# A change to a kernel

A Trainium2 kernel in raw Bass. Each change is traced through the code before it is run; then its result is given, and at the end why.

## The inputs

From the reference program:

~~~python
kernel_name = 'mk_seq_postln_d1_jaxref_r4_b59cee'
_drawn_inputs = setup_inputs
def setup_inputs(seed: int=0):
    np.random.seed(seed)
    _w = jnp.asarray
    def _L0_attn_setup():
        import jax, jax.numpy as jnp
        import numpy as np
        IN_FEATURES = 512
        HEAD_NUM = 64
        D = IN_FEATURES // HEAD_NUM
        SCALE = float(np.sqrt(D))
        key = jax.random.key(seed)
        ks = jax.random.split(key, 9)
        F = IN_FEATURES
        x = jax.random.normal(ks[0], (4, 256, F), dtype=jnp.float32)
        w = lambda k: jax.random.normal(k, (F, F), dtype=jnp.float32) * 0.02
        b = lambda k: jax.random.normal(k, (F,), dtype=jnp.float32) * 0.01
        return {'x': x, 'Wq': w(ks[1]), 'bq': b(ks[2]), 'Wk': w(ks[3]), 'bk': b(ks[4]), 'Wv': w(ks[5]), 'bv': b(ks[6]), 'Wo': w(ks[7]), 'bo': b(ks[8])}
    _L0_attn_in = _L0_attn_setup()
    def _L0_ffn_setup():
        import jax, jax.numpy as jnp
        import numpy as np
        TOPK = 6
        CAP = 256
        ROUTE_SCALE = 1.0
        key = jax.random.key(seed)
        k = jax.random.split(key, 6)
        B, T, C = (2, 512, 512)
        E, H, HS = (64, 64, 128)
        std = 0.01
        return {'x': jax.random.normal(k[0], (B, T, C), jnp.float32), 'w_gate': jax.random.normal(k[1], (C, E), jnp.float32) * std, 'w_shared_up': jax.random.normal(k[2], (C, 2 * HS), jnp.float32) * std, 'w_shared_down': jax.random.normal(k[3], (HS, C), jnp.float32) * std, 'w_up': jax.random.normal(k[4], (E, C, 2 * H), jnp.float32) * std, 'w_down': jax.random.normal(k[5], (E, H, C), jnp.float32) * std}
    _L0_ffn_in = _L0_ffn_setup()
    _d = {'L0_attn_x': _L0_attn_in['x'], 'L0_attn_Wq': _L0_attn_in['Wq'], 'L0_attn_bq': _L0_attn_in['bq'], 'L0_attn_Wk': _L0_attn_in['Wk'], 'L0_attn_bk': _L0_attn_in['bk'], 'L0_attn_Wv': _L0_attn_in['Wv'], 'L0_attn_bv': _L0_attn_in['bv'], 'L0_attn_Wo': _L0_attn_in['Wo'], 'L0_attn_bo': _L0_attn_in['bo'], 'L0_ffn_w_gate': _L0_ffn_in['w_gate'], 'L0_ffn_w_shared_up': _L0_ffn_in['w_shared_up'], 'L0_ffn_w_shared_down': _L0_ffn_in['w_shared_down'], 'L0_ffn_w_up': _L0_ffn_in['w_up'], 'L0_ffn_w_down': _L0_ffn_in['w_down']}
    _x0 = _d['L0_attn_x']
    _d['L0_attn_x'] = jax.random.normal(jax.random.fold_in(jax.random.key(seed), 1), (1, 2048, 512), dtype=_x0.dtype)
    del _x0
    return _d
def setup_inputs(seed=0):
    import zlib
    import numpy as np
    out = dict(_drawn_inputs(seed))
    spreads = {}
    factors = {'L0_attn_Wq': 8.0,
     'L0_attn_bq': 8.0,
     'L0_attn_Wk': 8.0,
     'L0_attn_bk': 8.0,
     'L0_attn_Wv': 7.693,
     'L0_attn_bv': 8.0,
     'L0_attn_Wo': 6.288,
     'L0_attn_bo': 5.907,
     'L0_ffn_w_gate': 8.0,
     'L0_ffn_w_shared_up': 8.0,
     'L0_ffn_w_shared_down': 8.0,
     'L0_ffn_w_up': 8.0,
     'L0_ffn_w_down': 8.0}
    for name, (base, spread) in spreads.items():
        noise = np.random.default_rng([zlib.crc32(name.encode()), seed]).standard_normal(out[name].shape)
        drawn = base * np.exp(spread * noise) if base else spread * noise
        out[name] = jnp.asarray(drawn.astype(out[name].dtype))
    for name, factor in factors.items():
        out[name] = (out[name] * factor).astype(out[name].dtype)
    return out
~~~

## The kernel

This version passes the check below. Parts that the changes do not touch are left out, as marked.

~~~python
from contextlib import ExitStack
import numpy as np
import concourse.bass as bass
from concourse import mybir
F32 = mybir.dt.float32
F32R = mybir.dt.float32r
BF16 = mybir.dt.bfloat16
U32 = mybir.dt.uint32
ALU = mybir.AluOpType
ACT = mybir.ActivationFunctionType
AX = mybir.AxisListType
P = 128
BANK = 512
# ... lines 14 to 24 left out
def build(nc, x, x_t, Wq, bq, Wk, bk, Wv, bv, Wo, bo, w_gate, w_sup, w_sdown, w_up, w_down, out):
    _, T, C = x.shape
    D = 64
    H = C // D
    SCALE = float(np.sqrt(8.0))
    E = w_gate.shape[2]
    HE = w_down.shape[1]
    HS = w_sdown.shape[0]
    KC = C // P
    TOPK, CAP, EPS = 6, 256, 1e-5
# ... lines 35 to 37 left out
    NCH = T // QC
# ... lines 39 to 44 left out
    ctx = ExitStack()
    with ctx:
        def sb(name, shape, dt=F32, stack=ctx):
            return stack.enter_context(nc.sbuf_tensor(name, shape, dt))
        def sem(name):
            return ctx.enter_context(nc.semaphore(name))
        def hbm(name, shape, dt=F32):
            return nc.dram_tensor(name, shape, dt).ap()
        q_hbm = hbm("q_hbm", (H // 2, 2, P, T))
        x1_hbm = hbm("x1_hbm", (T, C))
        disp_hbm = hbm("disp_hbm", (E * CAP, WITH))
# ... lines 56 to 58 left out
        pv_acc = ctx.enter_context(nc.psum_tensor("pv_acc", [P, BANK], F32))
        misc = ctx.enter_context(nc.psum_tensor("misc", [P, BANK], F32))
# ... lines 61 to 65 left out
        code_of = sb("code_of", [P, E], U32)
        att = ExitStack()
        rows_first = ExitStack()
# ... lines 69 to 71 left out
        rows_first.close()
        k_stack = sb("k_stack", [P, H, T], F32R, att)
        early = ExitStack()
        w_raw = [None] + [sb(f"w_raw{i}", [P, KC, C], F32, early) for i in (1, 2)]
        raw_k = ExitStack()
        w_raw[0] = sb("w_raw0", [P, KC, C], F32, raw_k)
        raw_k.close()
        q_hi = [sb("q_hi0", [P, 2 * BANK], F32R, early)]
        q_lo = [sb("q_lo0", [P, 2 * BANK], F32R, early)]
        q_hi.append(sb("q_hi1", [P, 2 * BANK], F32R, early))
        q_lo.append(sb("q_lo1", [P, 2 * BANK], F32R, early))
        x_lo = sb("x_lo", [P, NT, KC, P], F32R, early)
        early.close()
        v_pair = sb("v_pair", [P, NT, H, P], F32R, att)
        wo_sb = sb("wo_sb", [P, KC, C], F32, att)
        wg_sb = sb("wg_sb", [P, KC, E], F32, att)
        bo_all = sb("bo_all", [P, C], F32, att)
        before = sb("before", [P, P], BF16, att)
        ones_bf = sb("ones_bf", [P, P], BF16, att)
        iota_e = sb("iota_e", [P, E], F32, att)
        count_so_far = sb("count_so_far", [P, E], BF16, att)
# ... lines 93 to 95 left out
        pro = ExitStack()
# ... lines 97 to 99 left out
        v_rows = ExitStack()
        v_gap = sb("v_gap", [P, 2, C], F32, v_rows)
        v_plain = [sb(f"v_plain{i}", [P, 2, C], F32, v_rows) for i in range(2)]
        v_rows.close()
# ... lines 104 to 106 left out
        pro.close()
# ... lines 108 to 119 left out
        class Routing:
            def __init__(self, name):
# ... lines 122 to 125 left out
                self.score = sb(f"score{name}", [P, E], F32, att)
                self.top = sb(f"top{name}", [P, 8], F32, att)
                self.top_i = sb(f"top_i{name}", [P, 8], U32, att)
                self.picked = sb(f"picked{name}", [P, E], BF16, att)
            def over_turned(self, x1_t):
                self.x1_t = x1_t
                self.onehot = x1_t[:, 0:TOPK * E // P, :].rearrange("p a b -> p (a b)").rearrange(
                    "p (k e) -> p k e", e=E)
# ... lines 134 to 136 left out
        att.close()
        NB, NY, NU = 8, 4, 4
        late = ExitStack()
        rows_all = sb("rows_all", [P, NB, 2, WITH])
        rows = [rows_all[:, i, :, :] for i in range(NB)]
        sup_w = sb("sup_w", [P, KC, 2 * HS])
        sdown_w = sb("sdown_w", [HS, C])
        sup_hi = sb("sup_hi", [P, KC, 2 * HS], F32R)
        sup_lo = sb("sup_lo", [P, KC, 2 * HS], F32R)
        up_pairs = [sb(f"up_pair{i}", [P, 2, KC, 2 * HE]) for i in range(NB // 2 - 1)]
        routings[1].over_turned(sb("x1_t_late", [P, KC, P], F32, late))
        late.close()
        up_pairs.append(sb(f"up_pair{NB // 2 - 1}", [P, 2, KC, 2 * HE]))
        rows_hi = [sb(f"rows_hi{i}", [P, KC, CAP], F32R) for i in range(2)]
        rows_lo = [sb(f"rows_lo{i}", [P, KC, CAP], F32R) for i in range(2)]
        gate_e = [sb(f"gate_e{i}", [P, CAP]) for i in range(2)]
        gate_g = [sb(f"gate_g{i}", [P, CAP]) for i in range(2)]
        hid = [sb(f"hid{i}", [P, CAP]) for i in range(2)]
        base = sb("base", [P, NT, C])
        moe = ExitStack()
        down_w = [sb(f"down_w{i}", [2 * HE, C], F32, moe) for i in range(NB // 2)]
        y_out = [sb(f"y_out{i}", [P, 2, C], F32, moe) for i in range(NY)]
        up_hi = [sb(f"up_hi{i}", [P, KC, 2 * HE], F32R, moe) for i in range(NU)]
        up_lo = [sb(f"up_lo{i}", [P, KC, 2 * HE], F32R, moe) for i in range(NU)]
        row_at = sb("row_at", [P, 2 * E], U32, moe)
        hit = [sb(f"hit{i}", [P, 2, 2, TOPK], U32, moe) for i in range(2)]
        NP, ND = 13, 6
        rows_hi.append(sb("rows_hi2", [P, KC, CAP], F32R, moe))
        rows_lo.append(sb("rows_lo2", [P, KC, CAP], F32R, moe))
        up_pairs += [sb(f"up_pair{i}", [P, 2, KC, 2 * HE], F32, moe) for i in range(NB // 2, NP - 2)]
        down_w += [sb(f"down_w{i}", [2 * HE, C], F32, moe) for i in range(NB // 2, ND)]
        up_pairs += [sb(f"up_pair{i}", [P, 2, KC, 2 * HE], F32, moe) for i in range(NP - 2, NP)]
        moe.close()
        NG, BY_PE = 7, 3
        got = [sb(f"got{i}", [P, TOPK, C]) for i in range(NG)]
        f_stats = hid[0][:, 0:12].rearrange("p (t n) -> p t n", t=2)
        f_mv = hid[0][:, 12:12 + 2 * NT].rearrange("p (t n) -> p t n", n=2)
        f_rstd, f_shift = (hid[0][:, 44 + i * NT:44 + (i + 1) * NT] for i in range(2))
        g_const, g_lo, g_vlo, g_join, g_bias, g_root, g_count = (sem(f"pool_{n}") for n in (
# ... lines 176 to 180 left out
        p_flip, p_up, p_down = (sem(f"pe_{n}") for n in ("rows_turned", "up", "down"))
# ... lines 182 to 184 left out
        a_suphi, a_rhi, a_uphi, a_gate, a_y = (sem(f"act_{n}") for n in ("sup_hi", "rows_hi", "up_hi", "gate", "y"))
# ... lines 186 to 190 left out
        v_suplo, v_rlo, v_gate, v_hid, v_base, v_y = (sem(f"dve_{n}") for n in (
            "sup_lo", "rows_lo", "gate", "hid", "base", "y"))
# ... lines 193 to 196 left out
        d_bias, d_bv, d_once, d_wo, d_zero, d_sup = (sem(f"dma_{n}") for n in (
            "bias", "bv", "once", "wo", "zero", "sup"))
        d_qst, d_q = [sem(f"dma_q_store{i}") for i in range(2)], [sem(f"dma_q{i}") for i in range(2)]
# ... lines 200 to 206 stand in the diff
        d_down = [sem(f"dma_down{b}") for b in range(ND)]
        d_yzero, d_fill = sem("dma_y_zero"), sem("dma_zero_block")
# ... lines 209 to 214 left out
        NS = NT // 2
        V_LATE = 2
# ... lines 217 to 231 stand in the diff
        for s in range(LAST + LAG):
            takes += ([("turn", s - LAG)] if s >= LAG else []) + ([("scores", s)] if s < LAST else [])
            takes += [("v", NS - V_LATE + s)] if s < V_LATE else []
        for n in range(-LEAD, NI + 1):
# ... lines 236 to 239 left out
        for kind in ("flip", "up", "down"):
            takes += [(kind, NI + d) for d in range(DEFER)]
# ... lines 242 to 244 left out
        def wait_bank(e, take, bank):
# ... lines 246 to 256 left out
            elif kind == "turn" and bank == 0:
# ... lines 258 to 262 left out
            elif kind == "flip":
                e.wait_ge(v_rlo, n + 1)
            elif kind == "up":
                e.wait_ge(v_hid, n + 1)
            elif n < SH or n >= NI:
                e.wait_ge(v_base, n + 1 if n < SH else n - E + 1)
# ... lines 269 to 280 left out
        def y_made(e, g, t):
            if t or g % 2:
                e.wait_ge(a_y, g + 1)
            else:
# ... lines 285 to 294 stand in the diff
            if n >= SH + NY:
                e.wait_ge(d_y[n % NY], 32 * ((n - SH) // NY))
        def y_pair(n):
            return n + 1 if n == NI - 2 else SH + 2 * ((n - SH) // 2) + 2
        def x_piece(i):
            return (0, slice(i, i + 1)) if i < KC else (i - KC + 1, slice(0, KC))
        def w_piece(i):
            return (0, slice(i, i + 1)) if i < KC else (i - KC + 1, slice(0, KC))
# ... lines 303 to 311 left out
        AHEAD, K_ROUTE, END = NB - 1, 16, NCH - 1
# ... lines 313 to 343 left out
        def bank_of(c, j):
            return pv_acc if c == END and j else misc
        def after(n, part):
            return 3 * (n + LEAD) + part
        def split_at(n):
            g = n if n < NU else n + NU - SH if n >= SH else -1
            return range(g, g + 1) if 0 <= g < E else range(0)
        def group_of(n):
            return n if n < SH - 1 else NS - 1 if n == SH - 1 else n - NI + SH - 1
        def rows_of_item(n):
            return group_of(n) if n < SH else n - NI if n >= NI else (n - SH) % NB
        def rows_in(e, n):
            b = rows_of_item(n)
            g = E + b if n >= NI else n - SH if n >= SH else -NB
# ... lines 358 to 367 left out
        def load_rows(e, n):
            b = rows_of_item(n)
            if n >= NI:
                rows_free(e, b, E + b)
# ... lines 372 to 410 left out
        def load_down(e, pair):
# ... lines 412 to 416 left out
            else:
                e.wait_ge(p_down, y_pair(SH + 2 * (pair - ND)))
# ... lines 419 to 437 left out
        def sync(e):
# ... lines 439 to 465 left out
            for n in range(8):
                pair, g = divmod(n, 2)
                e.wait_ge(v_qlo, n + 1)
                for part, src in ((0, q_hi[g]), (1, q_lo[g])):
                    e.dma_start(q_hbm[pair, part, :, g * 2 * BANK:(g + 1) * 2 * BANK],
# ... lines 471 to 473 left out
            def load_q(m):
                c, h = divmod(m, H)
# ... lines 476 to 478 left out
                for half in (slice(0, D), slice(D, P)):
# ... lines 480 to 519 left out
            for s in range(LAST + LAG + 2):
# ... lines 521 to 523 left out
                mv, uv = divmod(s - LAG - 1, STEPS)
                if mv >= 0 and uv == STEPS - 1:
                    e.wait_ge(v_scaled, mv + 1)
                    e.dma_start(moved[0:D, :], scaled[D:P, :]).then_inc(d_moved, 16)
                    if mv % H == H - 1 and mv // H < END:
                        jobs.append(chunk_end(mv // H))
                mj, uj = divmod(s - LAG - 2, STEPS)
# ... lines 531 to 541 left out
                elif 2 * STEPS <= s < 2 * STEPS + E - Z_EARLY:
                    zero_disp(range(Z_EARLY + s - 2 * STEPS, Z_EARLY + s - 2 * STEPS + 1))
                elif s % 4 == 0 and E <= s < E + 4 * NZ:
                    e.dma_start(y_pieces[(s - E) // 4], zero_hbm[:, 0:2 * C]).then_inc(d_yzero, 16)
# ... lines 546 to 550 left out
            for pair in range(NB // 2, ND):
# ... lines 552 to 556 left out
            for n in range(SH - 2, NI):
                while loaded < NI and loaded <= n + (AHEAD if loaded < SH + NB else NB + 1):
                    load_rows(e, loaded)
                    loaded += 1
                for pair in range(ups, min(E // 2, (n + 2 * NP - SH + 4) // 2)):
# ... lines 562 to 568 stand in the diff
            e.wait_ge(d_yzero, 16 * NZ)
            for b in range(NY):
                e.wait_ge(d_y[b], 32 * (E // NY))
            for u in range(NT):
# ... lines 573 to 576 left out
                else:
                    for i in range(PIECES):
                        two = slice(2 * i, 2 * i + 2)
# ... lines 580 to 583 left out
        def gpsimd(e):
# ... lines 585 to 591 left out
            e.iota(iota_e[:, :], [[1, E]], base=0, channel_multiplier=0, allow_small_or_imprecise_dtypes=True)
            e.iota(code_row[:, :, :], [[P * TOPK, NT], [1, TOPK]], base=CODE_0, channel_multiplier=TOPK,
                   allow_small_or_imprecise_dtypes=True)
            e.iota(code_of[:, :], [[CODE_E, E]], base=CODE_0, channel_multiplier=0)
# ... lines 596 to 599 left out
            for g in range(NS):
                e.wait_ge(a_vhi, 2 * g + 2)
                src = v_plain[g % 2][:, 0, :].rearrange("p (h c) -> p h c", h=H)
                e.tensor_tensor(v_pair[:, 2 * g, :, D:P], src, v_pair[:, 2 * g, :, 0:D].bitcast(F32),
                                ALU.subtract).then_inc(g_vlo, 1)
# ... lines 605 to 616 left out
            def scatter(c, j, k):
                if k == 0:
                    e.wait_ge(v_code, 2 * c + j + 1)
                e.indirect_dma_start(
                    disp_hbm, bass.IndirectOffsetOnAxis(scat[j][:, k:k + 1], 0), sent_of_chunk(c, j), None,
                    bounds_check=E * CAP - 1, oob_is_err=False).then_inc(d_scat[j], 16)
            def chunk_end(c):
# ... lines 624 to 632 left out
                if c == 0:
                    e.wait_ge(d_zero, 16 * E)
# ... lines 635 to 663 left out
            for s in range(LAST + LAG + 2):
                r = s - LAG
                if 0 <= r < LAST and r % 2:
                    m, u = divmod(r, STEPS)
                    e.wait_ge(a_copy, r // 2 + 1)
                    e.tensor_tensor(p_lo[1][:, 2:4, :], prob[:, m % 2, :, (4 * u + 2) * P:(4 * u + 4) * P],
                                    p_hi[1][:, 2:4, :].bitcast(F32), ALU.subtract).then_inc(g_lo, 1)
                side_step(jobs)
                mv, uv = divmod(s - LAG - 1, STEPS)
                if mv >= 0 and uv == STEPS - 1 and mv % H == H - 1 and mv // H < END:
                    jobs.append(chunk_end(mv // H))
# ... lines 675 to 692 left out
            for n in range(-LEAD, NI + 1):
                for g in split_at(n):
                    if not low_by_dve(g):
# ... lines 696 to 698 left out
                        e.tensor_tensor(up_lo[g % NU][:, :, :], up_w(g),
                                        up_hi[g % NU][:, :, :].bitcast(F32), ALU.subtract).then_inc(g_wlo, 1)
# ... lines 701 to 725 left out
        def scalar(e):
# ... lines 727 to 742 left out
            for n in range(8):
# ... lines 744 to 747 left out
                for odd in range(2):
                    hi = slice(odd * D, (odd + 1) * D)
                    e.activation(k_stack[hi, 2 * pair + odd, g * 2 * BANK:(g + 1) * 2 * BANK],
                                 slot_of_take("k", n)[hi, :], ACT.Identity,
                                 bias=bias_k[hi, pair:pair + 1]).then_inc(a_khi, 1)
# ... lines 753 to 782 left out
            def raise_score(c, j):
                e.wait_ge(p_gate, 2 * c + j + 1)
                e.activation(routing_of(c, j).score[:, :], bank_of(c, j)[:, 0:E], ACT.Exp,
# ... lines 786 to 807 left out
            for s in range(LAST + LAG + 2):
                r = s - LAG
                m, u = divmod(r, STEPS)
                if 0 <= r < LAST:
# ... lines 812 to 815 left out
                    for half in range(2):
                        two = slice(2 * half, 2 * half + 2)
# ... lines 818 to 823 left out
                mv, uv = divmod(s - LAG - 1, STEPS)
                if mv >= 0 and uv == STEPS - 1 and mv % H == H - 1 and mv // H < END:
                    jobs.append(chunk_end(mv // H))
# ... lines 827 to 830 left out
                if 3 <= s < LAST + 3:
                    me, ue = divmod(s - 3, STEPS)
                    half, j = divmod(ue, QT)
# ... lines 834 to 838 left out
                if 0 <= r < LAST and u == 3:
# ... lines 840 to 842 left out
                    e.activation(scaled[:, :], misc[:, 0:QC], ACT.Copy).then_inc(a_spread, 1)
            attention_over(e)
            jobs = [last_end(END)]
            for n in range(-LEAD, NI + 1):
                for f in flips_at(n):
# ... lines 848 to 850 left out
                    e.activation(rows_hi[f % LEAD][:, :, :],
# ... lines 852 to 860 left out
                if 0 <= i < NI:
# ... lines 862 to 868 left out
                    else:
                        e.activation(gate_e[o][0:width, :], gate, ACT.Silu).then_inc(a_gate, 1)
                side_step(jobs)
# ... lines 872 to 878 stand in the diff
                side_step(jobs)
            for d in range(DEFER):
                e.wait_ge(p_flip, NI + d + 1)
                e.wait_ge(p_up, NI)
                e.activation(rows_hi[d][:, :, :],
                             slot_of_take("flip", NI + d)[:, :].rearrange("p (k q) -> p k q", k=KC),
                             ACT.Copy).then_inc(a_rhi, 1)
            for i in range(NI, NI + DEFER):
                width, gate = up_parts(i)[:2]
                e.wait_ge(p_up, i + 1)
                e.wait_ge(v_hid, i - 1)
# ... lines 890 to 912 left out
        def diag(u, k):
            return rows[DEFER + u % 2][:, 0, k * P:(k + 1) * P]
        def comb(u):
            return slots[u // 2 % 3][:, (u % 2) * BANK:(u % 2 + 1) * BANK]
        def up_parts(n):
# ... lines 918 to 925 stand in the diff
                e.wait_ge(a_whi, i + 1)
                e.tensor_tensor(w_lo[m % 2][:, ks, :], w_raw[m][:, ks, :], w_hi[m % 2][:, ks, :].bitcast(F32),
                                ALU.subtract).then_inc(v_wlo, 1)
            def split_x(i):
                g, ks = x_piece(i)
                four = slice(4 * g, 4 * g + 4)
                e.wait_ge(a_xhi, i + 1)
                e.tensor_tensor(x_lo[:, four, ks, :].rearrange("p t k q -> p k t q"),
                                x_raw[g][:, ks, :].rearrange("p k (t q) -> p k t q", t=4),
                                x_hi[:, four, ks, :].bitcast(F32).rearrange("p t k q -> p k t q"),
                                ALU.subtract).then_inc(v_xlo, 1)
# ... lines 937 to 941 left out
            for n in range(8):
                g, pair = divmod(n, H // 2)
                tok = slice(g * 2 * BANK, (g + 1) * 2 * BANK)
                for odd in range(2):
                    h, hi, lo = 2 * pair + odd, slice(odd * D, (odd + 1) * D), slice((1 - odd) * D, (2 - odd) * D)
                    e.wait_ge(a_khi, 2 * n + odd + 1)
                    e.scalar_tensor_tensor(
                        out=k_stack[lo, h, tok], in0=slot_of_take("k", n)[hi, :], scalar=bias_k[hi, pair:pair + 1],
                        in1=k_stack[hi, h, tok].bitcast(F32), op0=ALU.add, op1=ALU.subtract).then_inc(v_klo, 1)
# ... lines 951 to 955 left out
            for n in range(8):
                pair, g = divmod(n, 2)
                e.wait_ge(a_qhi, n + 1)
                e.scalar_tensor_tensor(
                    out=q_lo[g][:, :], in0=slot_of_take("q", n)[:, :], scalar=bias_q[:, pair:pair + 1],
                    in1=q_hi[g][:, :].bitcast(F32), op0=ALU.add, op1=ALU.subtract).then_inc(v_qlo, 1)
# ... lines 962 to 970 left out
            def low_v(g):
                e.wait_ge(a_vhi, 2 * g + 2)
                e.tensor_tensor(v_pair[:, 2 * g + 1, :, D:P],
                                v_plain[g % 2][:, 1, :].rearrange("p (h c) -> p h c", h=H),
                                v_pair[:, 2 * g + 1, :, 0:D].bitcast(F32), ALU.subtract).then_inc(v_vlo, 1)
# ... lines 976 to 992 left out
            def normalize(c, j):
                e.wait_ge(g_root, 2 * c + j + 1)
                to = rows_of_chunk(c, j)
                e.tensor_scalar(to, to, mean_var[j][:, 0:1], rstd[j][:, 0:1],
                                ALU.subtract, ALU.mult).then_inc(v_norm, 1)
            def score_experts(c, j):
                own, done, at = routing_of(c, j), v_route[j], K_ROUTE * c
                e.wait_ge(a_score, 2 * c + j + 1)
                e.tensor_scalar(own.score[:, :], own.score[:, :], 1.0, None, ALU.add).then_inc(done, 1)
                e.wait_ge(done, at + 1)
                e.reciprocal(own.score[:, :], own.score[:, :]).then_inc(done, 1)
            def choose(c, j):
                own, done, at = routing_of(c, j), v_route[j], K_ROUTE * c
                e.wait_ge(done, at + 2)
                e.max(own.top[:, :], own.score[:, :]).then_inc(done, 1)
                e.wait_ge(done, at + 3)
                e.max_index(own.top_i[:, :], own.top[:, :], own.score[:, :]).then_inc(done, 1)
                e.wait_ge(done, at + 4)
                e.tensor_copy(own.top_f[:, :], own.top_i[:, 0:TOPK]).then_inc(done, 1)
            def mark(c, j):
                own, done, at = routing_of(c, j), v_route[j], K_ROUTE * c
                e.wait_ge(done, at + 5)
                e.wait_ge(p_gate, 2 * c + j + 1)
                e.tensor_tensor(
                    own.onehot[:, :, :], iota_e[:, :].unsqueeze(1).to_broadcast([P, TOPK, E]),
                    own.top_f[:, :].unsqueeze(2).to_broadcast([P, TOPK, E]), ALU.is_equal).then_inc(done, 1)
            def mark_any(c, j):
                own, done, at = routing_of(c, j), v_route[j], K_ROUTE * c
                e.wait_ge(done, at + 6)
# ... lines 1022 to 1029 left out
            def pick_rank(c, j):
                own, done = routing_of(c, j), v_route[j]
                e.wait_ge(p_rank, 2 * c + j + 1)
                e.tensor_tensor(own.onehot[:, :, :], own.onehot[:, :, :],
                                bank_of(c, j)[:, 0:E].unsqueeze(1).to_broadcast([P, TOPK, E]),
                                ALU.mult).then_inc(done, 1)
            def find_place(c, j):
                own, done, at = routing_of(c, j), v_route[j], K_ROUTE * c
                e.wait_ge(done, at + 8)
                e.tensor_reduce(own.place[:, :], own.onehot[:, :, :], AX.X, ALU.add).then_inc(done, 1)
            def find_slots(c, j):
                own, done, at = routing_of(c, j), v_route[j], K_ROUTE * c
                e.wait_ge(done, at + 9)
# ... lines 1043 to 1046 left out
                e.wait_ge(done, at + 11)
                e.wait_ge(d_scat[j], 16 * TOPK * c)
                e.tensor_tensor(scat[j][:, :], own.slot_f[:, :], own.over[:, :], ALU.add).then_inc(done, 1)
            def sum_top(c, j):
                own, done, at = routing_of(c, j), v_route[j], K_ROUTE * c
                e.tensor_reduce(own.top_sum[:, :], own.top[:, 0:TOPK], AX.X, ALU.add).then_inc(done, 1)
                e.wait_ge(done, at + 13)
                e.reciprocal(own.top_sum[:, :], own.top_sum[:, :]).then_inc(done, 1)
            def share(c, j):
                own, done, at = routing_of(c, j), v_route[j], K_ROUTE * c
                e.wait_ge(done, at + 14)
                e.tensor_scalar(own.top[:, 0:TOPK], own.top[:, 0:TOPK], own.top_sum[:, 0:1], None,
                                ALU.mult).then_inc(done, 1)
            def keep_weights(c, j):
                own = routing_of(c, j)
                e.wait_ge(v_route[j], K_ROUTE * c + 15)
                e.scalar_tensor_tensor(out=weight_of[:, 2 * c + j, :], in0=own.place[:, :], scalar=float(CAP),
                                       in1=own.top[:, 0:TOPK], op0=ALU.is_lt, op1=ALU.mult).then_inc(v_route[j], 1)
            def route(c, j, clock, start):
                for tick, part in ((6, score_experts), (8, choose), (10, mark), (12, mark_any), (15, pick_rank),
                                   (16, write_codes), (17, find_place), (19, find_slots), (21, sum_top), (23, share)):
                    yield from clock(start + tick)
                    part(c, j)
            def last_end(c):
# ... lines 1071 to 1077 left out
                for j, choice, slots in ((0, after(-1, 2), after(-1, 2)), (1, after(0, 1), after(0, 2))):
# ... lines 1079 to 1081 left out
                    for part in (score_experts, choose, mark, mark_any, write_codes):
                        part(c, j)
                    yield from to(slots)
                    for part in (pick_rank, find_place, find_slots):
                        part(c, j)
                yield from to(after(1, 1))
                for j in range(2):
                    for part in (sum_top, share, keep_weights):
                        part(c, j)
# ... lines 1091 to 1112 left out
            for s in range(LAST + LAG + 2):
                side_step(jobs)
                r = s - LAG
                m, u = divmod(r, STEPS)
                if 0 <= r < LAST:
                    b = u % 2
                    view = slot_of_take("turn", r)[:, :].rearrange("p (t q) -> p t q", t=4)
                    for half in range(2 - u % 2):
                        two = slice(2 * half, 2 * half + 2)
                        e.wait_ge(a_phi, 2 * r + half + 1)
                        e.tensor_tensor(p_lo[b][:, two, :], view[:, two, :], p_hi[b][:, two, :].bitcast(F32),
                                        ALU.subtract).then_inc(v_lo, 1)
                mv, uv = divmod(s - LAG - 1, STEPS)
                if mv >= 0 and uv == STEPS - 1:
# ... lines 1127 to 1130 left out
                    e.tensor_tensor(scaled[:, :], pv_acc[:, 0:QC], scaled[:, :], ALU.mult).then_inc(v_scaled, 1)
                    if mv % H == H - 1 and mv // H < END:
                        jobs.append(chunk_end(mv // H))
                if s == LAST + 5:
                    e.wait_ge(a_suphi, 1)
                    e.tensor_tensor(sup_lo[:, :, :], sup_w[:, :, :], sup_hi[:, :, :].bitcast(F32),
                                    ALU.subtract).then_inc(v_suplo, 1)
                if s < LAST:
                    ms, us = divmod(s, STEPS)
                    half, j = divmod(us, QT)
# ... lines 1141 to 1163 left out
            def add_base(n):
                group = group_of(n)
                e.wait_ge(p_down, n + 1)
# ... lines 1167 to 1171 left out
            for n in range(-LEAD, NI + 1):
                for f in flips_at(n):
                    e.wait_ge(a_rhi, f + 1)
# ... lines 1175 to 1181 stand in the diff
                                    code_of[:, 2 * pair:2 * pair + 2].unsqueeze(2).unsqueeze(3).to_broadcast(
                                        [P, 2, 2, TOPK]), ALU.bitwise_xor).then_inc(v_rowat, 1)
                    e.wait_ge(v_rowat, 2 * pair + 1)
# ... lines 1185 to 1189 left out
                if 0 <= i < NI:
# ... lines 1191 to 1200 left out
                    else:
                        e.tensor_tensor(target, gate_e[o][0:width, :], value, ALU.mult).then_inc(v_hid, 1)
                side_step(jobs)
# ... lines 1204 to 1210 stand in the diff
                for g in split_at(n):
                    if low_by_dve(g):
                        e.wait_ge(a_uphi, g + 1)
                        e.wait_ge(p_up, SH + g - NU + 1)
                        e.tensor_tensor(up_lo[g % NU][:, :, :], up_w(g),
                                        up_hi[g % NU][:, :, :].bitcast(F32), ALU.subtract).then_inc(v_uplo, 1)
                side_step(jobs)
            for d in range(DEFER):
                e.wait_ge(a_rhi, NI + d + 1)
                e.tensor_tensor(rows_lo[d][:, :, :],
                                slot_of_take("flip", NI + d)[:, :].rearrange("p (k q) -> p k q", k=KC),
                                rows_hi[d][:, :, :].bitcast(F32), ALU.subtract).then_inc(v_rlo, 1)
            for i in range(NI, NI + DEFER):
                width, gate, value, target = up_parts(i)
                e.wait_ge(a_gate, i + 1)
                hid_free(e, i)
                e.tensor_tensor(target, gate_e[i % 2][0:width, :], value, ALU.mult).then_inc(v_hid, 1)
            for i in range(NI, NI + DEFER):
# ... lines 1229 to 1245 left out
            for n, part in enumerate(FINAL):
                tiles, done = slice(part.start, part.stop), measured(n) - 2
                for u in part:
# ... lines 1249 to 1256 left out
                for u in part:
                    measure_out(u, done - 2 * (part.stop - u))
                e.wait_ge(v_fin, done)
                e.tensor_scalar(f_mv[:, tiles, 1], f_mv[:, tiles, 1], EPS, None, ALU.add).then_inc(v_fin, 1)
                if LAST_TILE in part:
                    e.wait_ge(g_froot, 2 * n + 1)
                    e.tensor_scalar(base[:, LAST_TILE, :], base[:, LAST_TILE, :], f_mv[:, LAST_TILE, 0:1],
                                    f_rstd[:, LAST_TILE:LAST_TILE + 1], ALU.subtract, ALU.mult).then_inc(v_last, 1)
                else:
                    e.tensor_scalar(f_shift[:, tiles], f_mv[:, tiles, 0], -1.0, None, ALU.mult).then_inc(v_fin, 1)
        def tensor(e):
            def three_products(dst, weights, moving, done=None, first=lambda k: None):
                for k in range(KC):
                    first(k)
                    for n, (a, b) in enumerate(((0, 0), (0, 1), (1, 0))):
                        made = e.matmul(dst, weights[a](k), moving[b](k), start=(k, n) == (0, 0),
                                        stop=(k, n) == (KC - 1, 2))
                if done is not None:
                    made.then_inc(done, 1)
            def project(name, n, g, pair, w, halves=(0, 1)):
# ... lines 1277 to 1284 left out
                cols = slice(pair * P, (pair + 1) * P)
                for half in halves:
                    four = slice((2 * g + half) * 4, (2 * g + half + 1) * 4)
                    dst = slot[:, half * BANK:(half + 1) * BANK].rearrange("p (t q) -> p t q", t=4)
                    three_products(dst, [lambda k: w_hi[w][:, k, cols], lambda k: w_lo[w][:, k, cols]],
# ... lines 1290 to 1300 left out
            def make_v(g):
                wait_bank(e, ("v", g), 0)
                for t in range(2):
                    three_products(slot_of_take("v", g)[:, t * BANK:(t + 1) * BANK],
# ... lines 1305 to 1309 left out
            misc_read, late_read = [], [(v_scaled, NCH * H)]
            def reads_of(c, j):
                return late_read if c == END and j else misc_read
            def wait_misc(reads=misc_read):
                if reads:
                    e.wait_ge(*reads[-1])
            def out_project(c, j):
# ... lines 1317 to 1324 left out
                reads_of(c, j).append((v_resid, 2 * c + j + 1))
            def turn_x1(c, j):
# ... lines 1327 to 1332 left out
                reads_of(c, j).append((a_x1t, 2 * c + j + 1))
# ... lines 1334 to 1340 left out
            def rank(c, j):
                bank = bank_of(c, j)
# ... lines 1343 to 1346 left out
                e.matmul(bank[:, 0:E], ones_bf[:, :], count_so_far[:, :], start=False, stop=True).then_inc(p_rank, 1)
# ... lines 1348 to 1378 left out
            for s in range(LAST + LAG + 2):
                r = s - LAG
                m, u = divmod(r, STEPS)
# ... lines 1382 to 1392 left out
                if s < LAST:
                    ms, us = divmod(s, STEPS)
                    half, j = divmod(us, QT)
                    slot, qs = slot_of_take("scores", s), q_stack[ms % 2]
                    e.wait_ge(d_q[ms % 2], 32 * (ms // 2 + 1))
                    for n in range(2):
                        wait_bank(e, ("scores", s), n)
                        keys = slice(half * HALF + n * BANK, half * HALF + (n + 1) * BANK)
                        for part in range(2):
                            made = e.matmul(slot[:, n * BANK:(n + 1) * BANK], qs[:, part, j * P:(j + 1) * P],
                                            k_stack[:, ms % H, keys], start=part == 0, stop=part == 1)
# ... lines 1404 to 1408 left out
                mv, uv = divmod(rv, STEPS)
                if rv >= 0 and rv < LAST:
# ... lines 1411 to 1417 left out
                    for t in range(4):
# ... lines 1419 to 1425 left out
                        for part, src in enumerate((p_hi[b], p_lo[b])):
                            made = e.matmul(pv_acc[:, 0:QC], v_pair[:, kt, mv % H, :], src[:, t, :],
                                            start=kt == 0 and part == 0, stop=kt == NT - 1 and part == 1)
                    made.then_inc(p_pv, 1)
                    if uv == STEPS - 1 and mv % H == H - 1 and mv // H < END:
                        jobs.append(chunk_end(mv // H))
                side_step(jobs)
                if 0 <= r < LAST and u == 3:
                    e.wait_ge(v_inv, m + 1)
                    wait_misc()
                    for j in range(QT):
                        made = e.transpose(misc[:, j * P:(j + 1) * P], row_inv[:, j:j + 1].to_broadcast([P, P]),
                                           ident[:, :])
                    made.then_inc(p_spread, 1)
                    misc_read.append((a_spread, m + 1))
# ... lines 1441 to 1452 left out
            def rows_split(b):
                return [lambda k: rows_hi[b][:, k, :], lambda k: rows_lo[b][:, k, :]]
            def shared_up(i, b):
                e.wait_ge(v_rlo, i + 1)
                e.wait_ge(v_suplo, 1)
                wait_bank(e, ("up", i), 0)
                wait_bank(e, ("up", i), 1)
                for half in range(2):
                    cols = slice(half * HS, (half + 1) * HS)
                    three_products(slot_of_take("up", i)[:, half * CAP:(half + 1) * CAP],
                                   [lambda k: sup_hi[:, k, cols], lambda k: sup_lo[:, k, cols]], rows_split(b),
                                   p_up if half else None)
            def expert_up(i):
                e.wait_ge(v_rlo, i + 1)
# ... lines 1467 to 1476 stand in the diff
                wait_bank(e, ("down", n), 0)
                wait_bank(e, ("down", n), 1)
                e.wait_ge(v_hid, n + 1)
                for t in range(2):
                    made = e.matmul(slot[:, t * BANK:(t + 1) * BANK], hid[n % 2][:, t * P:(t + 1) * P],
                                    sdown_w[:, :], start=True, stop=True)
                made.then_inc(p_down, 1)
            def expert_down(items):
                pair = (items[0] - SH) // 2
                e.wait_ge(d_down[pair % ND], 16 * (pair // ND + 1))
                for i in items:
                    wait_bank(e, ("down", i), 0)
                    wait_bank(e, ("down", i), 1)
# ... lines 1490 to 1496 stand in the diff
                        if t:
                            made.then_inc(p_down, 1)
            jobs = [last_end(END)]
            for n in range(-LEAD, NI + 1):
# ... lines 1501 to 1512 stand in the diff
                side_step(jobs)
            for d in range(DEFER):
                flip(NI + d)
            for d in range(DEFER):
                shared_up(NI + d, d)
            for d in range(DEFER):
                shared_down(NI + d)
            e.wait_ge(v_base, NS)
            e.wait_ge(v_y, E // 2)
            e.wait_ge(a_y, E)
# ... lines 1523 to 1545 left out
def kernel(**inputs):
# ... lines 1547 to 1552 left out
    def pass_in(name, a):
        a = np.ascontiguousarray(a)
        arrays[name] = a
        args.append(nc.dram_tensor(name, a.shape, mybir.dt.from_np(a.dtype), kind="ExternalInput").ap())
# ... lines 1557 to 1567 left out
    for i, (shape, dtype) in enumerate(_OUTS):
        dt = mybir.dt.from_np(np.dtype(dtype))
        args.append(nc.dram_tensor(f"out_{i}", shape, dt, kind="ExternalOutput").ap())
# ... lines 1571 to 1573 left out
~~~

## The check

Each version is built for the chip and then run in the instruction-level simulator with its race detector on. The run must end, and the outputs must be finite and agree with the reference within bounds. A version can fail by a data race, a semaphore race, a deadlock, NaN or inf, wrong values, a read of memory that it has not written, or a refusal by the build. The simulator fills memory that was never written with NaN and refuses most reads of bytes that still belong to an earlier tile.

## Change 1, to the kernel above

~~~diff
--- before.py
+++ after.py
@@ -200,7 +200,7 @@
         d_moved, d_feats, d_st, d_st_late = (sem(f"dma_{n}") for n in ("moved", "feats", "x1_store", "x1_store_late"))
         d_scat = [sem(f"dma_scatter{j}") for j in range(2)]
         d_resid = [sem(f"dma_resid{j}") for j in range(QT)]
-        DEFER = 2
+        DEFER = 3
         SH = NT // 2 - DEFER
         NI = SH + E
         d_r, d_up = [sem(f"dma_rows{b}") for b in range(NB)], [sem(f"dma_up{b}") for b in range(NP)]
@@ -217,15 +217,11 @@
         def outputs_at(n):
             if n >= NI - 1:
                 return range(n - 1, n)
-            return range(n - 2, n) if n >= SH + 2 and n % 2 == 0 else range(0)
+            return range(n - 2, n) if n >= SH + 2 and (n - SH) % 2 == 0 else range(0)
         LEAD = 3
         def flips_at(n):
-            if n == SH - 3:
-                return range(0)
-            if n == SH - 2:
-                return range(SH, SH + 1)
-            if n == SH - 1:
-                return range(SH + 1, SH + 3)
+            if SH - 3 <= n < SH:
+                return range(SH, SH + 3) if n == SH - 1 else range(0)
             return range(n + LEAD, min(n + LEAD + 1, NI))
         takes = [("k", n) for n in range(8)]
         takes += [("q", n) for n in range(8)] + [("v", g) for g in range(NS - V_LATE)]
@@ -285,10 +281,10 @@
                 e.wait_ge(v_y, g // 2 + 1)
         def hid_free(e, n):
             if n >= NI:
-                e.wait_ge(p_down, NI)
+                e.wait_ge(p_down, max(NI, n - 1))
             elif n >= SH:
                 pair = (n - SH) // 2
-                e.wait_ge(p_down, SH - 1 if pair == 0 else SH + 2 * (pair - 1))
+                e.wait_ge(p_down, SH - 1 + SH % 2 if pair == 0 else SH + 2 * (pair - 1))
             elif n >= 2:
                 e.wait_ge(p_down, n - 1)
         def y_free(e, n):
@@ -562,7 +558,7 @@
                     load_up(e, pair)
                     ups = pair + 1
                 pair = (n - SH) // 2 + ND - 2
-                if n % 2 == 0 and ND <= pair < E // 2:
+                if (n - SH) % 2 == 0 and ND <= pair < E // 2:
                     load_down(e, pair)
             for d in range(DEFER):
                 load_rows(e, NI + d)
@@ -872,7 +868,7 @@
                 for i in outputs_at(n):
                     e.wait_ge(p_down, y_pair(i))
                     y_free(e, i)
-                    halves = slice(1 - i % 2, 2)
+                    halves = slice(1 - (i - SH) % 2, 2)
                     e.activation(y_out[i % NY][:, halves, :],
                                  slot_of_take("down", i)[:, :].rearrange("p (t n) -> p t n", t=2)[:, halves, :],
                                  ACT.Copy).then_inc(a_y, 1)
@@ -918,8 +914,9 @@
             if n < SH or n >= NI:
                 bank = slot_of_take("up", n)
                 return HS, bank[:, CAP:2 * CAP], bank[:, 0:CAP], hid[n % 2][:, :]
-            bank, pair = (pv_acc, misc)[n % 2], (n - SH) // 2
-            return HE, bank[0:HE, 0:CAP], bank[HE:2 * HE, 0:CAP], hid[pair % 2][(n % 2) * HE:(n % 2 + 1) * HE, :]
+            pair, odd = divmod(n - SH, 2)
+            bank = (pv_acc, misc)[odd]
+            return HE, bank[0:HE, 0:CAP], bank[HE:2 * HE, 0:CAP], hid[pair % 2][odd * HE:(odd + 1) * HE, :]
         def vector(e):
             def split_weights(i):
                 m, ks = w_piece(i)
@@ -1175,7 +1172,7 @@
                     e.tensor_tensor(rows_lo[f % LEAD][:, :, :],
                                     slot_of_take("flip", f)[:, :].rearrange("p (k q) -> p k q", k=KC),
                                     rows_hi[f % LEAD][:, :, :].bitcast(F32), ALU.subtract).then_inc(v_rlo, 1)
-                    if f < SH or f % 2 == 0:
+                    if f < SH or (f - SH) % 2 == 0:
                         continue
                     pair, b = (f - SH) // 2, rows_of_item(f - 1)
                     e.tensor_tensor(hit[pair % 2][:, :, :, :], rows_all[:, b:b + 2, :, C:WITH].bitcast(U32),
@@ -1204,7 +1201,7 @@
                 if 0 <= n < SH:
                     add_base(n)
                 for i in outputs_at(n):
-                    if i % 2 == 0:
+                    if (i - SH) % 2 == 0:
                         e.wait_ge(p_down, y_pair(i))
                         y_free(e, i)
                         e.tensor_copy(y_out[i % NY][:, 0, :], slot_of_take("down", i)[:, 0:BANK]).then_inc(v_y, 1)
@@ -1467,10 +1464,10 @@
                 if i >= SH + 2:
                     e.wait_ge(v_hid, i - 1)
                 else:
-                    wait_misc((late_read, misc_read)[i % 2])
+                    wait_misc((late_read, misc_read)[(i - SH) % 2])
                 low_made(e, i - SH)
                 w = (i - SH) % NU
-                three_products((pv_acc, misc)[i % 2][:, 0:CAP],
+                three_products((pv_acc, misc)[(i - SH) % 2][:, 0:CAP],
                                [lambda k: up_hi[w][:, k, :], lambda k: up_lo[w][:, k, :]], rows_split(i % LEAD), p_up)
             def shared_down(n):
                 slot = slot_of_take("down", n)
@@ -1490,7 +1487,7 @@
                 e.wait_ge(v_hid, items[-1] + 1)
                 for t in range(2):
                     for i in items:
-                        at = slice(i % 2 * HE, (i % 2 + 1) * HE)
+                        at = slice((i - SH) % 2 * HE, ((i - SH) % 2 + 1) * HE)
                         made = e.matmul(slot_of_take("down", i)[:, t * BANK:(t + 1) * BANK],
                                         hid[pair % 2][at, t * P:(t + 1) * P], down_w[pair % ND][at, :],
                                         start=True, stop=True)
@@ -1501,12 +1498,14 @@
                 for f in flips_at(n):
                     flip(f)
                 side_step(jobs)
+                if n == SH - 1:
+                    shared_down(n)
                 if 0 <= n + 1 < SH:
                     shared_up(n + 1, (n + 1) % LEAD)
                 elif SH <= n + 1 < NI:
                     expert_up(n + 1)
                 side_step(jobs)
-                if 0 <= n < SH:
+                if 0 <= n < SH - 1:
                     shared_down(n)
                 if outputs_at(n):
                     expert_down(outputs_at(n))
~~~

### Trace

1. The hunks in order.
- `DEFER` goes 2 to 3, so `SH` = 8-3 = 5 and `NI` = 69 (before: 6 and 70). This also moves `diag`, the deferred loops and the `takes` tail.
- `outputs_at` takes parity relative to `SH`. `flips_at` puts flips SH..SH+2 all at n = SH-1.
- `hid_free` gets new `p_down` thresholds for deferred items and pair 0.
- The `load_down` trigger, the ACT `halves`, `up_parts`, the `hit` xor, the DVE `y_out` copy, `expert_up` and `expert_down` all take parity from `(i - SH)`. These touch pv_acc, misc, hid, y_out and down_w.
- On PE, `shared_down(SH-1)` moves ahead of `expert_up(SH)`.

2. Outputs, run by hand: n=7 gives 5,6; n=9 gives 7,8; n=67 gives 65,66; n=68 gives 67; n=69 gives 68. All 64 experts appear once. `y_pair(67)` = 68 because 67 == NI-2, and `y_pair(68)` = 5+62+2 = 69. Pair 0 waits at 7. PE adds one to `p_down` per item, so these counts are exact.

3. Flips: n=-3..1 give 0..4; n=2,3 give none; n=4 gives 5,6,7; n=5 gives 8; n=65 gives 68. None is missing or repeated.

4. Can three flips in a row at n=4 deadlock over the three two-bank slots? Taking slots in take order, up(4)=s, down(3)=s+1, flip5=s+2, flip6=s, flip7=s+1, down(4)=s+2. Flip 6 then waits `v_hid` 5, the product of up(4). Flip 7 waits `v_base` 4, which `add_base(3)` supplies in DVE's iteration 3. down(4) waits `v_rlo` 6. The open point is whether ACT forms gate 4 before its flip copies at n=4; the definition of `i` is left out. In the passing version flip SH+2 at n=SH-1 already stood on the slot of up(SH-1) and needed gate SH-1 first. With `i = n` that version would have locked, so gate n+1 is made in iteration n. No cycle arises here.

5. The hid buffers: shared item 4 uses hid[0], and so does pair 0. `hid_free` for pair 0 now waits `SH - 1 + SH % 2` = 5, so down(4) has read hid[0]. Is that reachable? `if n == SH - 1: shared_down(n)` puts down(4) before `expert_up(5)`, and it needs only `v_hid` 5. Pair 1 (hid[1], last used by item 3) waits 5, and pair 2 waits 7. In the tail, items 69, 70, 71 use hid[1], hid[0], hid[1]. Their thresholds are 69, 69, 70, and 70 means that down(69) has read hid[1]. PE issues the three ups and then the downs; down(69) needs only `v_hid` 70, so DVE's wait for 70 can be met.

6. Tail slots: three flips, three ups, three downs. up(69+d) reuses flip(69+d)'s slot after `v_rlo` 70+d. down(69+d) reuses up's slot after `v_hid` 70+d. The base wait `n - E + 1` gives 6, 7, 8 = NS. Groups are 0..3, 7, 4, 5, 6, each once. This is consistent.

7. Expert banks: item 5 goes to pv_acc and waits late_read; item 6 goes to misc and waits misc_read. From item 7, `v_hid` i-1 covers the reader of the same bank two items back. Partition halves in `up_parts` and `expert_down` use the same parity: expert 0 at 0:64, expert 1 at 64:128. ACT's `halves` and DVE's copy also agree with `y_made(e, g, t)`, which counts g from the first expert. `y_out[i % NY]` with `32 * ((n - SH) // NY)`: item 9 reuses buffer 1 of item 5 and waits 32. Correct.

8. Loads: `(n + 2 * NP - SH + 4) // 2` at n=3 is 14, as at n=4 before, relative to SH. `load_down` at n=9 gives pair 6 = ND. `split_at` gives 0..3 for n=0..3 and 4 at n=5; none is skipped. Buffers 4, 5 and 6 now have no shared user; the count in `rows_in` and the body of `rows_free` are left out, so that cannot be settled here.

9. `diag` moves to rows[3] and rows[4], clear of the deferred loads in rows 0, 1, 2. Its writers' waits are left out.

10. The deferred row splits now reach a third buffer. ACT writes `rows_hi[d]` for d=2, DVE writes `rows_lo[2]`, and `shared_up(NI + d, d)` reads both through `rows_split(2)`. Where do these live? `rows_hi.append(sb("rows_hi2", [P, KC, CAP], F32R, moe))` places them on the `moe` stack, unlike entries 0 and 1. After `moe.close()` the `got` buffers are allocated over that space.

11. Bytes per partition from the start of moe: four down_w 8192; four y_out to 24576; four up_hi to 32768; four up_lo to 40960; row_at to 41472; two hit to 41664. rows_hi2 is 41664..45760 and rows_lo2 45760..49856. Each got is 6*512*4 = 12288, so got[3] is 36864..49152 and got[4] begins at 49152. got[3] covers all of rows_hi2 and most of rows_lo2; got[4] covers the rest.

12. What orders the gathers into got against the deferred splits? With DEFER = 2 the deferred items used entries 0 and 1 only, outside moe, so the last moe use was the experts' work. Gathered rows need all y stores, and item 68's y copy follows `p_down` 69, which PE reaches after `p_up` 69. That chain frees moe for the old version. It says nothing about item 71: `rows_hi[2]` is written after `p_up` NI, in ACT's tail after its last `a_y`, and PE reads it in `shared_up(71, 2)` afterwards. The last y store and the gathers may proceed meanwhile. The Trainium skill's architecture page says that engines run in parallel and synchronize only through semaphores, and its DMA page gives the completion semaphore as the ordering available.

13. The gather code (lines 701 to 725) is left out, so a wait for `p_up` of NI + DEFER or later cannot be excluded. No printed hunk adds one, the old code had no need of one, and the ACT, DVE and PE tail waits shown do not mention got. A gather landing between the deferred split and its reads would also corrupt item 71's rows, but the detector should report the overlap.

14. Weighing: parity, slots, hid and counters hold on the printed lines. The fault that stands out is the lifetime of rows_hi2 and rows_lo2, now used after the point where got may take over the same bytes. The forecast is an unordered access between the deferred split, or its matmul reads, and the gathers into got[3] and got[4]. The remaining doubt is the unseen gather wait.

Verdict before the run: it fails with a data race (chance of passing: 24 in 100).

### Result

The version failed with a data race.

~~~text
RaceCondition: Single-core race (core 0)
WRITE(got3) without proper synchronization with prior op READ(rows_hi2) which is DVE instruction #1515, but this WRITE is only synchronized with DVE instructions through #1512. The current op is SDMA packets on HWDGE queue of SP (qSPDynamicHW) engines 0,1,2,3,4,5,6,7,8,9,10,11,12,13,14,15 (#542 on engine 0).
Prior Instruction I-9974 : DVE TensorTensor wait:S[act_rows_hi]>=72 out=[dt.float32r@rows_lo2_set:[[1024, 128], [1, 1024]]] in=[dt.float32@slot0_set:[[1024, 128], [1, 1024]], dt.float32@rows_hi2_set:[[1024, 128], [1, 1024]]] op=AluOpType.subtract  update:S[dve_rows_lo]++1
Current Instruction I-1127 :  SP DMACopy out=[dt.float32@got3_set:[[3072, 128], [1, 3072]]] in=[dt.float32@y_hbm_set+1179648:[[3072, 128], [1, 3072]]] queue=qSPDynamicHW mode=Copy oob_is_err=True cce_op=AluOpType.bypass single_packet=False ant_dge_precooked=True  update:S[dma_got3]+=16
~~~

## Trying a fix

Steps 10 to 12 found this. The message's `got3` write, an SP DMA of tile 3, lacks order after DVE #1515's read of `rows_hi2`; its waits reach only #1512. `e.wait_ge(p_up, NI + DEFER)` before tile 3 covers ACT, DVE and PE, also for `got[4]`.

~~~diff
--- before.py
+++ after.py
@@ -567,4 +567,6 @@
                 e.wait_ge(d_y[b], 32 * (E // NY))
             for u in range(NT):
+                if u == 3:
+                    e.wait_ge(p_up, NI + DEFER)
                 if u >= NG:
                     e.wait_ge(v_acc, acc_before(u - NG + 1))
~~~

`p_up` reaches 72 only after `shared_up(71, 2)`, which waited for `v_rlo` 72, so every user of `rows_hi2` and `rows_lo2` is finished. SP has already issued the deferred row loads, and the printed tails need no `got` data before that count, so no cycle appears. Tiles 0 to 2 stop at byte 36864, below both buffers. The remaining risk is a second fault in the left-out final code, such as the waits of the `diag` writers. Chance of passing: 82 in 100.

The patched version passed the check.

The run confirms that the added wait closes the race and builds no deadlock; the patched version was not run on a chip. It is a cure: `p_up` of NI + DEFER comes after the last reads of the shared bytes, and `DEFER = 3` stays. Given up is any overlap of the loads from tile 3 on with the deferred ups, also for buffers past `got[4]`, which share no byte with the pair. No other printed place needs mending.

## Why change 1 failed

The deciding rule, from the code's allocation and the Trainium skill's architecture page: reused bytes need a semaphore between engines. At `DEFER = 2` the deferred items used only entries 0 and 1, outside `moe`, so SP's waits on the expert outputs were enough. A chip could be harmed too: a copy can land in item 71's rows, or a late split overwrite got3 (not run).

The trace in hindsight. Steps 10 to 12 decided it: the stack of `rows_hi2`, the byte overlap and the missing order. Steps 12 to 14 misname the writer: "the gathers into got" is, for got3, a plain SP DMACopy from y_hbm. Step 13's "The gather code (lines 701 to 725)" points into `gpsimd`; this writer is SP's, and its `d_yzero` and `d_y` waits are printed in `sync`.

Step 5's "it needs only `v_hid` 5" leaves out the bank waits: down(4) also waits `v_rlo` 6, as step 4 says; no fault follows from it. Step 4's slot order and gate order, and the doubts of steps 8 and 9, rested on left-out lines; the patched version keeps all of these and passes in the simulator. Step 13's unseen wait is settled: the failing version had none that covered the late subtract before got3.

To carry over. When a change raises the number of items run after the main loop, list every buffer index that they newly reach, find the stack each was allocated on, and check that whatever reuses those bytes waits for the late items too.
